# A change to a kernel

A Trainium2 kernel in raw Bass. Each change is traced through the code before it is run; then its result is given, and at the end why.

## The inputs

From the reference program:

~~~python
kernel_name = 'mk_vit_tower_d2_tok_img1024_r4_e839d7'
~~~

The reference program's inputs, by name, type and shape:

~~~text
x: float32 [16, 3, 96, 96]
L0_tok_ln1_w: float32 [768]
L0_tok_ln1_b: float32 [768]
L0_tok_lin_w: float32 [768, 256]
L0_tok_lin_b: float32 [256]
L0_tok_ln2_w: float32 [256]
L0_tok_ln2_b: float32 [256]
L0_tok_pos_embedding: float32 [1, 37, 256]
L0_tok_cls_token: float32 [1, 1, 256]
L0_attn_Wq: float32 [256, 256]
L0_attn_bq: float32 [256]
L0_attn_Wkv: float32 [32, 256]
L0_attn_bkv: float32 [32]
L0_attn_Wo: float32 [256, 256]
L0_attn_bo: float32 [256]
L0_ffn_gate_w: float32 [256, 8]
L0_ffn_gate_bias: float32 [8]
L0_ffn_w_gate: float32 [8, 256, 128]
L0_ffn_w_up: float32 [8, 256, 128]
L0_ffn_w_down: float32 [8, 128, 256]
L0_ffn_sw_gate: float32 [256, 256]
L0_ffn_sw_up: float32 [256, 256]
L0_ffn_sw_down: float32 [256, 256]
L1_attn_Wq: float32 [256, 256]
L1_attn_bq: float32 [256]
L1_attn_Wk: float32 [256, 256]
L1_attn_Wv: float32 [256, 256]
L1_attn_bv: float32 [256]
L1_attn_Wo: float32 [256, 256]
L1_attn_bo: float32 [256]
L1_attn_lna_w: float32 [256]
L1_attn_lnc_w: float32 [16]
L1_attn_lnd_w: float32 [16]
L1_attn_Wlq: float32 [16, 16]
L1_attn_blq: float32 [16]
L1_attn_Wlk: float32 [16, 16]
L1_attn_blk: float32 [16]
L1_attn_Wlv: float32 [16, 16]
L1_attn_blv: float32 [16]
L1_attn_temp: float32 []
L1_attn_threshold: float32 []
L1_attn_factor: float32 []
L1_ffn_w_gate: float32 [768, 256]
L1_ffn_w_up: float32 [768, 256]
L1_ffn_w_down: float32 [256, 768]
~~~

## The kernel

This version passes the check below. Parts that the changes do not touch are left out, as marked.

~~~python
from contextlib import ExitStack
import concourse.bass as bass
from concourse import mybir
F32 = mybir.dt.float32
ALU = mybir.AluOpType
ACT = mybir.ActivationFunctionType
AX = mybir.AxisListType
P = 128
B = 16
NG = 6
T = NG * NG + 1
PS = 16
NC = 3
D = 256
KD = D // P
HD = 16
NH = 8
NT = B * T
TT = 5
LAST = NT - (TT - 1) * P
NP = TT * P
# ... lines 22 to 29 left out
NE = 8
EI = 128
NX = NE + 2
FI = 768
FC = FI // P
FN = FC * NT
# ... lines 36 to 48 left out
TF = 2 * NH
CF = B * TF
# ... lines 51 to 57 left out
PK = 2 * NC
# ... lines 59 to 62 left out
def fills():
    def channel(c, gs=range(2)):
        f.extend((("xp", 2 * c + half, g), "act") for g in gs for half in range(2))
    f = [(("ln",), "act")]
    f.extend((("ad", t), "act") for t in range(TT))
    channel(0)
    f.append((("cs",), "act"))
    channel(1, (0,))
    f.append((("mr",), "act"))
    f.append((("cr",), "dve"))
    channel(1, (1,))
    channel(2)
    f.append((("rt",), "rates"))
    f.extend((("y", t), "dve") for t in range(TT))
    f.extend((("wT", n), "act") for n in ("q0", "o0"))
    f.append((("wkvT",), "act"))
    f.append((("xT", 0, 0), "act"))
    f.append((("bq",), "act"))
    f.append((("wl",), "dve"))
    f.append((("wn",), "dve"))
    f.extend((("xT", 0, i), "act") for i in (1, 2))
# ... lines 84 to 105 stand in the diff
                f.append((("d", min(e - 1, NE), i), "dve"))
    f.append((("fw", 0), "act"))
    f.append((("xT", 2, 0), "act"))
    f.append((("xT", 2, 1), "late"))
    f.append((("fw", 1), "act"))
# ... lines 111 to 142 stand in the diff
        if a < 3:
            f.extend((("nc", "q", a + 1, u), "dve") for u in us)
# ... lines 145 to 150 stand in the diff
    f.append((("mx", 0), "dve"))
    f.extend((("ga", o, c), "act") for o in range(FC) for c in range(2))
    f.append((("mx", 1), "dve"))
    f.extend((("up", c), "act") for c in range(len(UC)))
    f.extend((("mx", n), "dve") for n in (2, 3, 4))
    f.extend((("dn", t), "dve") for t in range(TT))
    return f
FILLS = fills()
FILL = {key: n for n, (key, _) in enumerate(FILLS)}
assert len(FILL) == len(FILLS)
ROOTS = ["image", *(("embedded", t) for t in range(2))]
for _t in range(2, TT):
    ROOTS.extend((("placed", _t - 2), ("embedded", _t)))
ROOTS.extend(("placed", _t) for _t in range(TT - 2, TT))
ROOTS.extend(("ffn", "latent", "late", "first"))
ROOT = {key: n + 1 for n, key in enumerate(ROOTS)}
# ... lines 167 to 169 left out
for _who in ("act", "dve", "rates", "values", "late"):
    for _n, _key in enumerate(k for k, w in FILLS if w == _who):
# ... lines 172 to 176 left out
CONSTANT_OF = (2, 6, 9, 7, 10, 0, 1, 5)
def build(nc, i, out):
    with ExitStack() as ctx:
        def sb(name, *shape):
            return ctx.enter_context(nc.sbuf_tensor(name, list(shape), F32))
        def sem(name):
            return ctx.enter_context(nc.semaphore(name))
        QK = CB * KW
        VX = 6 * 3 * 2 * 2 * HD
        XI = NC * PS * NG * PS
        BIG = XI + PK * NT + 3 * KD * NE * EI
        big = sb("big", P, BIG)
        small = sb("small", P, 2 * VX + 3 * FC * D)
        probs = big[:, 0:2 * RT * SLOTS * T].rearrange("p (u t s k) -> p u t s k", u=2, t=RT, s=SLOTS)
        assert 2 * RT * SLOTS * T <= 2 * QK
        vals = small[:, 0:VX].rearrange("p (g s h d) -> p g s h d", g=6, s=3, h=2)
        at = [0]
        def cut(region, n):
            at[0] += n
            return region[:, at[0] - n:at[0]]
        img = cut(big, XI)
        patT = cut(big, PK * NT).rearrange("p (k t) -> p k t", k=PK)
        patT_bt = patT.rearrange("p k (t b) -> p k b t", b=B)
        w_eg = cut(big, KD * NE * EI).rearrange("p (k e i) -> p k e i", k=KD, e=NE)
        w_eu = cut(big, KD * NE * EI).rearrange("p (k e i) -> p k e i", k=KD, e=NE)
        w_sg = cut(big, KD * D).rearrange("p (k i) -> p k i", k=KD)
        w_su = cut(big, KD * D).rearrange("p (k i) -> p k i", k=KD)
        k_two, k_three = (cut(big, KD * D).rearrange("p (k n) -> p k n", k=KD) for _ in range(2))
        assert at[0] <= BIG and at[0] - 2 * KD * D >= KD * B * P * 3
        at[0] = 2 * QK
        w_ed = cut(big, NE * D).rearrange("p (e n) -> p e n", e=NE)
        w_sd = cut(big, KD * D).rearrange("p (k n) -> p k n", k=KD)
        assert at[0] <= XI + PK * NT
        at[0] = 0
        fkeys = [cut(big, KD * B * P).rearrange("p (u m h k) -> p u m h k", u=2, m=B, h=NH) for _ in range(3)]
        at[0] = 0
        gate = cut(big, FC * NT)
        up = cut(big, FC * NT)
        sig = cut(big, FC * NT)
        sig_int = cut(big, FC * NT // 2).bitcast(U16)
        gate_int, up_int, silu_int = (v.bitcast(I32) for v in (gate, up, sig))
        at[0] = 0
        raw = {n: cut(small, KD * D).rearrange("p (o i) -> p o i", o=KD) for n in ("q0", "o0")}
        raw_kv = cut(small, D)
        raw.update({n: cut(small, KD * D).rearrange("p (o i) -> p o i", o=KD) for n in ("v1", "o1", "q1", "k1")})
        at[0] = 2 * VX
        fraw = [cut(small, FC * D) for _ in range(3)]
        assert PK * D == FC * D and 2 * VX + FC * D >= at[0] - 2 * FC * D
        lin_w = fraw[2].rearrange("p (k n) -> p k n", k=PK)
        at[0] = 0
        fvalsT = cut(small, KD * B * P).rearrange("p (u m n) -> p u m n", u=2, m=B)
        h = sb("h", P, TT, D)
        xn = sb("xn", P, TT, D)
        xT = sb("xT", P, KD, NP)
        att = sb("att", P, KD * NP)
        attT = att[:, :].rearrange("p (k t) -> p k t", k=KD)
        wT = {n: sb("wT_" + n, P, KD, D) for n in raw}
        composed = {"q": wT["q1"], 1: wT["k1"], 2: k_two, 3: k_three}
        wkvT = sb("wkvT", P, KD, 2, HD)
        fT = [sb("fT0", P, KD, FI), sb("fT1", P, KD, FI), sb("fT2", P, FC, D)]
        patches = [v[0:96, :, :].rearrange("p a b -> p (a b)").rearrange("p (n e) -> p n e", n=NG) for v in fT]
# ... lines 238 to 247 left out
        cur = sb("cur", P, B // 2 * D)
        turned_heads = cur[:, 0:2 * CF].rearrange("p (u t) -> p u t", u=2)
        xc = xT[:, :, 0:CF].rearrange("p k (u t) -> p k u t", u=2)
        v_tok = cur[:, 4 * CF:6 * CF].rearrange("p (u n) -> p u n", u=2)
        at[0] = 0
        ln_rows = cut(cur, PV // 2)[0:4, :]
        mean_row, c_row = cut(cur, D), cut(cur, D)
        ln_cols = cut(cur, 4 * NC).rearrange("p (c v k) -> p c v k", c=NC, v=2)
        col_sums = cut(cur, D)
        ln_spread = cut(cur, PK * P).rearrange("p (k m) -> p k m", k=PK)
        of_group = cut(cur, TT * NG).rearrange("p (t w) -> p t w", t=TT)
        rtok = cut(cur, TT)
        hid = cur[:, 0:3 * NT].rearrange("p (n t) -> p n t", n=3)
        passes = sb("passes", P, NG * D)
        pass_out = [passes[:, n * KD * CF:(n + 1) * KD * CF].rearrange("p (k t) -> p k t", k=KD) for n in range(2)]
        q_base = passes[:, 4 * CF:6 * CF].rearrange("p (u t) -> p u t", u=2)
        squares_n = qT[:, 0:2 * CF].rearrange("p (u t) -> p u t", u=2)
# ... lines 265 to 267 left out
        cen_all = sb("cen", P, NR * CF)
# ... lines 269 to 271 left out
        sqr_all = sb("sqr", P, NR * CF)
        sqr = sqr_all[:, :].rearrange("p (n t) -> p n t", n=NR)
        r_lin, r_ln2w = (sqr_all[:, n * D:(n + 1) * D] for n in range(2))
        rsd_all = sb("rsd", P, NR * CF)
        rsd = rsd_all[:, :].rearrange("p (n t) -> p n t", n=NR)
        token_all = rsd_all[:, 0:NP]
        token_of = rsd_all[0:TR, 0:NT].rearrange("p (t b) -> p b t", b=B)
        cmpa, cmpb = (rsd_all[:, n * TT * NE * NE:(n + 1) * TT * NE * NE].rearrange(
# ... lines 280 to 293 left out
        ident = sb("ident", P, P)
# ... lines 295 to 309 left out
        wlT = sb("wlT", P, 11, P)
        bl = sb("bl", P, 4)
        cst = sb("cst", P, 16)
        c_heads, c_into_q, c_keys, c_q1 = (cst[:, 0:6].rearrange("p (a f) -> p a f", f=KD), cst[:, 6:10].rearrange("p (a f) -> p a f", f=KD),
                                           cst[:, 10:13], cst[:, 13:15])
        cst_parts = sb("cst_parts", P, len(CONSTANT_OF), 6)
        biases = sb("biases", P, 6)
# ... lines 317 to 333 left out
        logits = probs_all[0:NE, 0:NP]
        sc = sb("sc", P, TT, NE)
# ... lines 336 to 347 left out
        emptied_by = {"act": sem("act_emptied"), "dve": sem("dve_emptied"), "rates": sem("rates_emptied"),
                      "values": sem("values_emptied"), "late": sem("late_emptied")}
# ... lines 350 to 375 left out
        keys_rooted = sem("keys_rooted")
        keys_normed_dve = sem("keys_normed_dve")
# ... lines 378 to 402 left out
        q_bias_ready = sem("q_bias_ready")
        constants_ready = sem("constants_ready")
        def filled(eng, key):
            eng.wait_ge(bank_filled, FILL[key] + 1)
        def emptied(eng, key):
            who, nth = NTH[key]
            eng.wait_ge(emptied_by[who], nth)
        def bank_of(key):
            return banks[FILL[key] % 8]
        def take(eng, key):
            filled(eng, key)
            return bank_of(key)
# ... lines 415 to 420 left out
        def _(sp):
# ... lines 422 to 467 left out
            for t in range(TT):
                n = P if t < TT - 1 else LAST
                emptied(sp, ("dn", t))
                sp.dma_start(ot[t * P // B:(t * P + n) // B], h[0:n, t, :]).then_inc(out_stored, 16)
            sp.wait_ge(out_stored, 16 * TT)
        @block.gpsimd
        def _(pool):
# ... lines 475 to 486 left out
            pool.tensor_copy(token_of, row_of.unsqueeze(1).to_broadcast([TR, B, T])).then_inc(tokens_ready, 1)
# ... lines 488 to 580 left out
            for u in range(2):
                pool.wait_ge(keys_normed_dve, u + 1)
# ... lines 583 to 588 left out
            for a in (2, 3):
                for u in range(2):
                    pool.wait_ge(keys_rooted, KEYS[a, u] + 1)
# ... lines 592 to 599 left out
        def _(act):
# ... lines 601 to 605 left out
            def empty(ins):
                ins.then_inc(emptied_by["act"], 1)
# ... lines 608 to 615 left out
            def inverse_root(rows, cols, scale=1.0, bias=eps_c):
                roots[0] += 1
                act.wait_ge(var_ready, roots[0])
                link(act.activation(var[0:rows, cols], mv[0:rows, cols, 1], ACT.Ln, scale=scale, bias=bias[0:rows, 0:1]))
                act.activation(rstd[0:rows, cols], var[0:rows, cols], ACT.Exp, scale=-0.5).then_inc(rstd_ready, 1)
# ... lines 621 to 641 left out
            def attn_weight(n):
                b = take(act, ("wT", n))
                empty(act.copy(wT[n].rearrange("p k o -> p (k o)"), b[:, :]))
            def powers(n):
                b = take(act, ("pw", n))
                empty(act.copy(wlT[:, 5 + 3 * n:8 + 3 * n, :].rearrange("p m n -> p (m n)"), b[:, 0:3 * P]))
# ... lines 648 to 659 left out
            def turned(n, scales=None, js=range(3)):
                for j in js:
                    b = take(act, ("xT", n, j))
                    tiles = 2 if j < 2 else 1
                    for k in range(KD):
                        dst = xT[:, k, 2 * j * P:(2 * j + tiles) * P].rearrange("p (t c) -> p t c", c=P)
                        src = b[:, 0:tiles * D].rearrange("p (t k c) -> p t k c", k=KD, c=P)[:, :, k, :]
                        if scales is None:
                            ins = act.copy(dst, src)
                        else:
                            ins = act.mul(dst, src, scales[:, k:k + 1])
                    empty(ins)
            root_of("placed", TT - 2)
            def tokens_turned(j):
                b = take(act, ("xT", 0, j))
                tiles, ts = (2, 2 * P // B) if j < 2 else (1, LAST // B)
                for k in range(KD):
# ... lines 677 to 680 left out
                    else:
                        ins = act.copy(dst, b[:, k * P:k * P + LAST].rearrange("p (t b) -> p t b", b=B))
# ... lines 683 to 685 left out
            empty(act.copy(bqh[:, :], b[:, 0:2 * NH]))
# ... lines 687 to 704 left out
            def probs_turned(u, t):
                b = take(act, ("PT", u, t))
                n = min(P, R - t * P)
                empty(act.copy(probsT[u][:, :, t * P:t * P + n], b[0:G3, 0:3 * P].rearrange("p (g r) -> p g r", g=3)[:, :, 0:n]))
            def heads_out(u, g):
                b = take(act, ("PV", u, g))
                m = CB * u + 4 * g
                empty(act.copy(attT[:, :, 0:NT].rearrange("p i (t b) -> p b i t", b=B)[:, m:m + 4],
# ... lines 713 to 728 left out
            for g in range(2):
                heads_out(1, g)
            def weight_turned(n):
# ... lines 732 to 755 stand in the diff
                        b = take(act, ("g", e, c))
# ... lines 757 to 762 stand in the diff
            b = take(act, ("xT", 2, 0))
            empty(act.mul(xT[:, 0, 0:CF].rearrange("p (b t) -> p t b", t=TF),
                          b[:, 0:CF].rearrange("p (t b) -> p t b", b=B), c_lna[:, 0:1]))
            weight_turned(1)
            act.wait_ge(constants_ready, 1)
            act.wait_ge(scales_in_use, 1)
            us = range(2)
            def keys_squared_(a, u):
                b = take(act, ("nc", "k", a, u))
                bias = c_keys[:, a - 1:a]
                if a > 1:
                    act.activation(cen[:, KEYS[a, u] - 2, :], b[:, 0:CF], ACT.Identity, bias=bias)
                if a == 3:
                    act.wait_ge(keys_rooted, KEYS[1, u] + 1)
                empty(act.activation(sqr[:, KEYS[a, u] % NR, :], b[:, 0:CF], ACT.Square, bias=bias))
            def keys_root(a, u):
                b = take(act, ("nv", a, u))
                v = rsd[:, KEYS[a, u] % NR, :]
                if a == 3:
                    act.wait_ge(keys_normed_dve, u + 1)
                empty(act.activation(v, b[:, 0:CF], ACT.Ln, bias=eps_c[:, 0:1]))
                emptied(act, ("nv", a, u))
                act.activation(v, v, ACT.Exp, scale=-0.5).then_inc(keys_rooted, 1)
# ... lines 786 to 794 left out
            def queries_root(a):
# ... lines 796 to 799 left out
                empty(act.activation(v, b[:, 0:2 * B], ACT.Ln, bias=eps_c[:, 0:1]))
# ... lines 801 to 805 left out
            def fprobs_turned(a, u):
                if a > 1:
                    filled(act, ("O", a - 1, u))
                else:
                    act.wait_ge(pads_cleared, 1)
                b = take(act, ("fPT", a, u))
                for f in range(KD):
                    ins = act.copy(fprobsT[:, u, TF + f * CF:TF + (f + 1) * CF].rearrange("p (b c) -> p b c", b=CB)[:, :, 0:TF],
                                   b[:, 0:CF].rearrange("p (b f t) -> p b f t", b=CB, f=KD)[:, :, f, :])
                empty(ins)
# ... lines 816 to 827 left out
                keys_squared_(1, u)
            for u in us:
                keys_root(1, u)
# ... lines 831 to 859 stand in the diff
                if a < 3:
                    for u in us:
                        next_base(a, u)
                if a == 2:
                    for j in (1, 2):
                        b = take(act, ("xT", 3, j))
# ... lines 866 to 871 stand in the diff
                    for u in us:
                        queries_squared(a + 1, u)
                if a == 1:
                    for u in us:
                        keys_root(3, u)
            for n in range(6, 9):
                weight_turned(n)
            inverse_root(P, slice(0, 2))
            act.preload_act_table(ACT.Sigmoid)
# ... lines 881 to 885 left out
            for o in range(FC):
                if o == FC - 1:
                    act.wait_ge(mx_ready, 2)
                for c in range(2):
                    b = take(act, ("ga", o, c))
                    empty(act.copy(gate[:, o * NT + c * HP:o * NT + (c + 1) * HP], b[:, 0:HP]))
            b = take(act, ("up", 0))
            empty(act.copy(up[:, 0:512], b[:, :]))
            emptied(act, ("up", 0))
            for n, (lo, hi) in enumerate(PARTS):
                act.wait_ge(gate_on_grid, n + 1)
                link(act.activation(sig[:, lo:hi], gate_int[:, lo:hi], ACT.Sigmoid, scale=qs[:, 1, 0:1]))
                act.activation(sig_int[:, lo:hi], sig[:, lo:hi], ACT.Identity, scale=SIG_STEPS).then_inc(sig_done, 1)
            act.wait_ge(up_scaled, 1)
            for c, (lo, hi) in enumerate(UC):
# ... lines 901 to 910 left out
        def _(dve):
# ... lines 912 to 922 left out
            def empty(ins):
                ins.then_inc(emptied_by["dve"], 1)
# ... lines 925 to 933 left out
            def make_table():
                dve.wait_ge(tokens_ready, 1)
                dve.tensor_reduce(table[0:TR, D + 1:DA], ident[0:TR, 1:T].rearrange("p (g w) -> p w g", g=NG), AX.X, ALU.add)
                dve.tensor_copy(table[0:TR, D:D + 1], ident[0:TR, T + 1:TR]).then_inc(table_ready, 1)
# ... lines 938 to 1008 left out
            ins.then_inc(emptied_by["rates"], 1)
# ... lines 1010 to 1020 left out
            def small_biases():
                b = take(dve, ("bl",))
                empty(dve.tensor_copy(bl[:, :], b[:, 0:4]))
                emptied(dve, ("bl",))
                dve.tensor_copy(biases[:, 0:2], c_bv1)
                dve.tensor_copy(biases[:, 2:4], bl[:, 2:4])
                dve.tensor_scalar(biases[:, 4:6], c_bq1, KSCALE, None, ALU.mult).then_inc(q_bias_ready, 1)
# ... lines 1028 to 1097 left out
            link(dve.tensor_reduce(image_rows16[:, :, :], ident.rearrange("p (j s k) -> p s k j", j=4, s=2), AX.X, ALU.add))
# ... lines 1099 to 1136 left out
            emptied(dve, ("bq",))
            for g in range(0, 6, 2):
                b = take(dve, ("q0", g))
# ... lines 1140 to 1146 stand in the diff
                v = vb.rearrange("p (u g) d -> p u g d", u=2)
                link(dve.memset(vb[64:G3, :, :], 0.0))
                link(dve.tensor_tensor(v[:, :, 0:2, :], b[0:G3, :, 0:2, :], bv[0:G3].to_broadcast([G3, 2, 2, HD]), ALU.add))
                ins = dve.tensor_tensor(v[0:2 * T, :, 2, :], b[0:2 * T, :, 2, :],
                                        bv_row[0:2 * T, :].unsqueeze(1).to_broadcast([2 * T, 2, HD]), ALU.add)
                ins.then_inc(emptied_by["values"], 1)
                dve.tensor_copy(first[:, 0:1], ident[0:T, 0:1]).then_inc(values_in, 1)
# ... lines 1154 to 1158 left out
                scores(1, j)
            values()
            for j in range(2, 4):
# ... lines 1162 to 1167 stand in the diff
                v = fraw[w].rearrange("p (n k) -> p n k", k=BLK)
                s_ = bs[:, w, :].unsqueeze(2).to_broadcast([P, FC * NB, BLK])
                i_ = bi[:, w, :].unsqueeze(2).to_broadcast([P, FC * NB, BLK])
# ... lines 1171 to 1173 left out
                elif step == 1:
                    link(dve.tensor_scalar(bs[:, w, :], bs[:, w, :], 1.0 / QWT, TINY, ALU.mult, ALU.max))
                    link(dve.reciprocal(bi[:, w, :], bs[:, w, :]))
                elif step == 2:
                    link(dve.tensor_tensor(v, v, i_, ALU.mult))
                elif step == 3:
                    link(dve.tensor_scalar(fraw[w], fraw[w], MAGIC, MAGIC, ALU.add, ALU.subtract))
# ... lines 1181 to 1184 left out
            emptied(dve, ("lgT",))
# ... lines 1186 to 1201 left out
            link(dve.tensor_tensor(sfc, sc[:, :, :], r_gb[:, :].unsqueeze(1).to_broadcast([P, TT, NE]), ALU.add))
# ... lines 1203 to 1207 left out
            top2(tmp, erk, NE)
# ... lines 1209 to 1212 left out
            link(dve.tensor_tensor(route[:, :, :], route[:, :, :], den.unsqueeze(2).to_broadcast([P, TT, NE]), ALU.mult))
# ... lines 1214 to 1263 left out
            add_expert(NE, (1,))
            b = take(dve, ("xT", 2, 1))
            dve.tensor_scalar(xT[:, 1, 0:CF].rearrange("p (b t) -> p t b", t=TF), b[:, 0:CF].rearrange("p (t b) -> p t b", b=B),
                              c_lna[:, 1:2], None, ALU.mult).then_inc(emptied_by["late"], 1)
            add_expert(NE, (2,))
            for j in (1, 2):
                emptied(dve, ("d", NE, j))
# ... lines 1271 to 1274 left out
            filled(dve, ("d", NE, 2))
            def padded(v, u):
                return v[:, u, TF:].rearrange("p (m t) -> p m t", t=2 * TF)[:, :, 0:TF]
            def queries(a, u):
                b = take(dve, ("nc", "q", a, u))
                if a == 1:
                    dst = queries_n[:, u, TF:].rearrange("p (f b t) -> p f b t", f=KD, t=2 * TF)[:, :, :, 0:TF]
                    empty(dve.tensor_tensor(dst, b[:, 0:CF].rearrange("p (f b t) -> p f b t", f=KD, t=TF),
                                            c_q1.unsqueeze(2).unsqueeze(3).to_broadcast([P, KD, CB, TF]), ALU.add))
                else:
                    dve.wait_ge(q_base_ready, 2 * (a - 2) + u + 1)
                    dve.wait_ge(q_squared, 2 * (a - 2) + u + 1)
                    empty(dve.tensor_tensor(padded(queries_n, u), b[:, 0:CF].rearrange("p (m t) -> p m t", t=TF),
                                            q_base[:, u, :].rearrange("p (m t) -> p m t", t=TF), ALU.add))
            def keys_over_heads(a, u):
                lo = POOL_HEADS[a - 1]
                dve.tensor_tensor(fkeys[a - 1][:, u, :, lo:NH, :],
                                  keys_n[:, u, 0:CF].rearrange("p (m k) -> p m k", m=B).unsqueeze(2).to_broadcast([P, B, NH - lo, TF]),
                                  k_w[:, a - 1, lo:NH].unsqueeze(1).unsqueeze(3).to_broadcast([P, B, NH - lo, TF]),
                                  ALU.mult).then_inc(fkeys_spread_dve, 1)
            def values_spread(u, j):
                b = take(dve, ("vr", u, j))
# ... lines 1297 to 1299 left out
            def convergence():
# ... lines 1301 to 1307 left out
                for f in range(KD):
                    v = pass_out[1][:, :, f * P:(f + 1) * P]
                    ins = dve.tensor_scalar(v, v, dfs[:, 3:4], c_late[:, f:f + 1], ALU.mult, ALU.add)
# ... lines 1311 to 1318 stand in the diff
                dve.scalar_tensor_tensor(out=keys_n[:, u, 0:CF], in0=b[:, 0:CF], scalar=c_keys[:, 0:1], in1=rsd[:, u, :],
# ... lines 1320 to 1327 stand in the diff
                b = take(dve, ("fS", a, u))[:, 0:CF].rearrange("p (n k) -> p n k", k=TF)
                v = fprobs[:, u, :].rearrange("p (n k) -> p n k", k=TF)
                link(dve.tensor_reduce(fmax[:, u, :], b, AX.X, ALU.max))
                link(dve.tensor_tensor(v, b, fmax[:, u, :].unsqueeze(2).to_broadcast([P, B, TF]), ALU.subtract))
            def rooted(a, u):
                dve.wait_ge(q_rooted, a)
                v = fprobs[:, u, :].rearrange("p (n k) -> p n k", k=TF)
                empty(dve.tensor_tensor(v, v, q_root[:, u, :].unsqueeze(2).to_broadcast([P, B, TF]), ALU.mult))
# ... lines 1336 to 1338 left out
            for a in (1, 2, 3):
                if a == 2:
                    dve.wait_ge(rstd_ready, ROOT["late"])
# ... lines 1342 to 1369 left out
                elif a == 2:
# ... lines 1371 to 1542 left out
        def _(pe):
# ... lines 1544 to 1547 left out
            def fill(key):
                n = FILL[key]
                assert n == at_fill[0], key
                at_fill[0] += 1
                if n >= 8:
                    emptied(pe, FILLS[n - 8][0])
                return banks[n % 8]
            def full(ins):
                ins.then_inc(bank_filled, 1)
# ... lines 1557 to 1559 left out
            def product(out_, pairs):
                for n, (a_, b_) in enumerate(pairs):
                    ins = pe.matmul(out_, a_, b_, start=(n == 0), stop=(n == len(pairs) - 1))
                return ins
# ... lines 1564 to 1612 left out
            def small_biases():
                ci = rep_i.rearrange("p h d -> p (h d)")
                cc_ = rep_c.rearrange("p h d -> p (h d)")
                b = fill(("bl",))
                for m, (n, c_) in enumerate(((0, cc_), (1, cc_), (2, ci), (1, ci))):
                    ins = product(b[:, m:m + 1], [(c_, blr[:, n:n + 1])])
                full(ins)
# ... lines 1620 to 1648 left out
            def attn_weight(n):
                b = fill(("wT", n))
                for k in range(KD):
                    for o in range(KD):
                        ins = pe.transpose(b[:, k * D + o * P:k * D + (o + 1) * P], raw[n][:, o, k * P:(k + 1) * P], ident[:, :])
                full(ins)
# ... lines 1655 to 1660 left out
            q_, k_, v_, nk, nv = range(5)
            def powers(n):
                b = fill(("pw", n))
                for m, (left, right) in enumerate(((nk, KEY_POWER[n]), (nv, (OWN, TWICE)[n]), (nv, (q_, INTO_Q[0])[n]))):
                    ins = product(b[:, m * P:(m + 1) * P], [(wlT[:, left, :], wlT[:, right, :])])
                full(ins)
# ... lines 1667 to 1673 left out
            def turn(n, ready, awake=0, js=range(3)):
                for j in js:
                    b = fill(("xT", n, j))
                    if j == js[0]:
                        keep_awake(b, awake)
                    for t in range(2 * j, min(2 * j + 2, TT)):
                        if n == 0 and t < TT - 2:
                            pe.wait_ge(xn_by_pool, t + 1)
                        else:
                            pe.wait_ge(xn_ready, ready + t + 1)
                        for k in range(KD):
                            at_ = (t % 2) * D + k * P
                            ins = pe.transpose(b[:, at_:at_ + P], xn[:, t, k * P:(k + 1) * P], ident[:, :])
                    full(ins)
# ... lines 1688 to 1718 left out
            def values_of_tokens():
                b = fill(("v0",))
                for u in range(2):
                    for g in range(3):
                        rows = (3 if g < 2 else 2) * T
                        at_ = CH * u + G3 * g
                        ins = product(b[0:rows, (3 * u + g) * HD:(3 * u + g + 1) * HD],
                                      [(xT[:, k, at_:at_ + rows], wkvT[:, k, 1, :]) for k in range(KD)])
                full(ins)
            def attention_scores(u):
                bs_ = [fill(("S", u, j)) for j in range(4)]
                for t in range(RT):
                    for s in range(2):
                        for j in range(4):
                            rows = slice(32 * j, 32 * j + HD)
# ... lines 1734 to 1739 left out
            def probs_turned(u):
# ... lines 1741 to 1743 left out
                for t in range(RT):
                    b = fill(("PT", u, t))
                    for g in range(3):
                        ins = pe.transpose(b[0:G3, g * P:(g + 1) * P],
                                           probs[:, u, t, 3 * g:3 * g + 3, :].rearrange("p s k -> p (s k)"), ident[:, :])
# ... lines 1749 to 1765 left out
            def project(n, w, js=range(3)):
                for j in js:
                    b = fill(("wo", n, j))
                    for t in range(2 * j, min(2 * j + 2, TT)):
                        rows = P if t < TT - 1 else LAST
# ... lines 1771 to 1787 stand in the diff
            project(0, wT["o0"])
            def weight_turned(n):
                w, j = n // 3, n % 3
                pe.wait_ge(fw_ready, w + 1)
                b = fill(("fw", n))
                for x in range(2):
                    for o in range(2):
                        if w < 2:
                            src = fraw[w][:, (2 * j + o) * D + x * P:(2 * j + o) * D + (x + 1) * P]
                        else:
# ... lines 1798 to 1828 stand in the diff
                emptied(pe, ("u", e if e < NE else e + 1, 1))
                for j in range(3):
                    b = fill(("d", e, j))
                    for t in range(2 * j, min(2 * j + 2, TT)):
                        rows = P if t < TT - 1 else LAST
                        ins = product(b[0:rows, (t % 2) * D:(t % 2 + 1) * D],
# ... lines 1835 to 1845 stand in the diff
                            columns(("g", e, c), lambda k: w_sg[:, k, part_], cols_)
                            columns(("u", e, c), lambda k: w_su[:, k, part_], cols_)
                if 1 <= e <= NE or e == NX:
                    down(min(e - 1, NE))
            weight_turned(0)
            latent = [fill(("xT", 2, k)) for k in range(KD)]
            for t in range(2):
                pe.wait_ge(xn_ready, XN_LATENT + t + 1)
                for k in range(KD):
                    ins = pe.transpose(latent[k][:, t * P:(t + 1) * P], xn[:, t, k * P:(k + 1) * P], ident[:, :])
                    if t:
                        full(ins)
            weight_turned(1)
# ... lines 1859 to 1861 left out
            xf = xT[:, :, 0:CF].rearrange("p k (b t) -> p k b t", t=TF)
            def projection(key, w):
                u = key[-1]
                b = fill(key)
                for f in range(KD):
                    ins = product(b[:, f * P:(f + 1) * P].rearrange("p (b t) -> p b t", t=TF),
                                  [(w[:, k, f * P:(f + 1) * P], xf[:, k, u * CB:(u + 1) * CB, 0:TF]) for k in range(KD)])
                full(ins)
            def variance(a, u):
                emptied(pe, ("nc", "k", a, u))
                b = fill(("nv", a, u))
                full(product(b[:, 0:CF], [(mean_m.rearrange("p h d -> p (h d)"), sqr[:, KEYS[a, u] % NR, :])]))
            def values_by_key(u, js):
                for j in js:
                    b = fill(("vr", u, j))
                    rows = slice(32 * j, 32 * j + 32)
                    for s in range(2):
                        ins = product(b[:, s * D:(s + 1) * D], [(image_rows[rows, s, :, :].rearrange("p h k -> p (h k)"), v_tok[rows, u, :])])
                    full(ins)
            def logits_of(a, u):
# ... lines 1882 to 1885 left out
                for im in range(CB):
                    g, n = im % 4, im // 4
                    ins = product(b[32 * g:32 * g + 32, n * P:(n + 1) * P],
# ... lines 1889 to 1892 left out
            def query_variance(a):
                b = fill(("fV", a))
                for u in us:
                    pe.wait_ge(q_squared, 2 * (a - 1) + u + 1)
                    for n in range(2):
                        ins = product(b[:, u * B + n * NH:u * B + (n + 1) * NH],
                                      [(squares_n[:, u, n * P:(n + 1) * P], mean_m[:, :, 0])])
                full(ins)
            def heads_through(a, u, m):
                b = fill(("out", a, u))
                full(product(b[:, 0:CF], [(wlT[:, m, :], turned_heads[:, u, :])]))
# ... lines 1904 to 1923 stand in the diff
                logits_of(a, 0)
# ... lines 1925 to 1940 stand in the diff
                    for n in range(2):
# ... lines 1942 to 1947 stand in the diff
                if a == 3:
                    pe.wait_ge(df_ready, 1)
                    b = fill(("df",))
                    full(product(b[:, 0:1], [(ones[:, :], dfs[:, 0:1])]))
                for u in us:
                    emptied(pe, ("fPT", a, u))
                    if a == 1:
                        emptied(pe, ("vr", u, 3))
# ... lines 1956 to 1958 left out
                    for im in range(CB):
                        g, n = im % 4, im // 4
                        ins = product(b[32 * g:32 * g + 32, n * P:(n + 1) * P],
                                      [(fprobsT[:, u, 32 * m + TF * (1 - f):32 * m + TF * (1 - f) + 32], fvalsT[:, u, 2 * im + f, :])
                                       for f, m in ((0, im), (1, CB + im))])
# ... lines 1964 to 1969 stand in the diff
                    for n in range(2):
                        ins = pe.transpose(b[:, n * P:(n + 1) * P], fheads[:, u, n * P:(n + 1) * P], ident[:, :])
                    full(ins)
                if a < 3:
                    for u in us:
                        emptied(pe, ("OT", a, u))
                        b = fill(("nc", "q", a + 1, u))
                        full(product(b[:, 0:CF], [(wlT[:, INTO_Q[a - 1], :], turned_heads[:, u, :])]))
                if a == 1:
                    for u in us:
                        variance(3, u)
# ... lines 1981 to 1986 stand in the diff
            for n in range(6, 9):
                weight_turned(n)
            def maximum(n, awake=0):
# ... lines 1990 to 1992 left out
                full(pe.transpose(b[:, 0:P], mx[:, n:n + 1].to_broadcast([P, P]), ident[:, :]))
            turn(3, XN_FIRST, awake=8, js=(0,))
            maximum(0)
            for o in range(FC):
                for c in range(2):
                    columns(("ga", o, c), lambda k: fT[0][:, k, o * P:(o + 1) * P], slice(c * HP, (c + 1) * HP),
                            2 if (o, c) == (0, 0) else None)
            maximum(1, awake=4)
            for c, (lo, hi) in enumerate(UC):
                b = fill(("up", c))
                at_ = lo
                while at_ < hi:
                    o, t = divmod(at_, NT)
                    n = min(hi - at_, NT - t)
                    ins = product(b[:, at_ - lo:at_ - lo + n],
                                  [(fT[1][:, k, o * P:(o + 1) * P], xT[:, k, t:t + n]) for k in range(KD)])
# ... lines 2009 to 2012 left out
            for t in range(TT):
# ... lines 2014 to 2017 left out
                for o in range(FC):
                    if o == 0:
                        pe.wait_ge(o_ready, t + 2 if t else 1)
                    if t == 0 and o == FC // 2:
                        pe.wait_ge(o_ready, 2)
                    ins = pe.matmul(b[0:rows, 0:D], gate[:, o * NT + t * P:o * NT + t * P + rows], fT[2][:, o, :],
                                    start=(o == 0), stop=(o == FC - 1))
# ... lines 2025 to 2049 left out
~~~

## The check

Each version is built for the chip and then run in the instruction-level simulator with its race detector on. The run must end, and the outputs must be finite and agree with the reference within bounds. A version can fail by a data race, a semaphore race, a deadlock, NaN or inf, wrong values, a read of memory that it has not written, or a refusal by the build. The simulator fills memory that was never written with NaN and refuses most reads of bytes that still belong to an earlier tile. The race detector takes semaphore waits and drains, with what follows from them, as order. Queue order serves between TensorE's matmuls and transposes, except in the row-tile case below; on another engine it does not order a compute instruction's write after an earlier compute instruction's read, whatever the distance. It also counts as data races, when nothing orders them, two engines on one PSUM bank and 32-partition quadrant, reads included; two matmuls from different row tiles of one tiling mode into one bank and quadrant; and two Pool instructions in which different Q7 cores both read or both write the same 16 partitions, the cores being counted from each operand's start partition. A wait on an engine's compute instruction covers its earlier compute instructions. Most reads of SBUF or PSUM bytes last written under another tensor's name are refused, padding included.

## Change 1, to the kernel above

~~~diff
--- before.py
+++ after.py
@@ -84,22 +84,27 @@
     f.append((("k0",), "dve"))
     for g in range(6):
         f.append((("q0", g), "act" if g % 2 else "dve"))
-    f.append((("bl",), "dve"))
     f.extend((("S", u, j), "dve") for u in range(2) for j in range(4))
     f.append((("v0",), "values"))
+    f.append((("bl",), "dve"))
     for u in range(2):
         f.extend((("PT", u, t), "act" if u == 0 or t % 2 == 0 else "dve") for t in range(RT))
         f.extend((("PV", u, g), "act") for g in range(2))
+    f.append((("pw", 0), "act"))
     f.extend((("wo", 0, j), "dve") for j in range(3))
-    f.extend((key, "act") for key in (("pw", 0), ("wc", "q"), ("pw", 1), ("wc", 1), ("wc", 2), ("wc", 3), ("cst",)))
+    f.extend((key, "act") for key in (("wc", "q"), ("pw", 1), ("wc", 1), ("wc", 2)))
     for i in range(3):
         f.append((("xT", 1, i), "act"))
+    f.append((("wc", 3), "act"))
     f.extend((("lg", c), "act") for c in range(2))
-    f.append((("lgT",), "act"))
     for e in range(NX + 1):
+        if e == 1:
+            f.append((("cst",), "late"))
         if e < NX:
             for c in range(2):
                 f.append((("g", e, c), "act"))
+                if (e, c) == (0, 0):
+                    f.append((("lgT",), "late"))
                 f.append((("u", e, c), "dve"))
         if 1 <= e <= NE or e == NX:
             for i in range(3):
@@ -111,32 +116,34 @@
     us = range(2)
     f.extend((("nc", "k", 1, u), "act") for u in us)
     for u in us:
+        f.append((("nv", 1, u), "act"))
         f.append((("nc", "q", 1, u), "dve"))
-        f.append((("nv", 1, u), "act"))
     f.append((("wT", "v1"), "act"))
-    f.extend((("fw", n), "act") for n in (2, 3, 4, 5))
-    f.append((("wT", "o1"), "act"))
     f.extend((("nc", "k", 2, u), "act") for u in us)
-    f.extend((("vt", u), "act") for u in us)
     for a in (1, 2, 3):
         f.append((("fS", a, 0), "dve"))
         f.append((("fV", a), "act"))
         f.append((("fS", a, 1), "dve"))
         if a == 1:
+            f.extend((("vt", u), "act") for u in us)
             f.extend((("vr", 0, j), "dve") for j in range(4))
-            f.extend((("vr", 1, j), "act" if j < 2 else "dve") for j in range(4))
         else:
             f.extend((("out", a - 1, u), "act") for u in us)
         if a == 2:
             f.extend((("xT", 3, i), "late") for i in (1, 2))
+        if a == 3:
+            f.extend((("fw", n), "late") for n in (2, 3))
         f.extend((("fPT", a, u), "act") for u in us)
         if a == 1:
+            f.extend((("vr", 1, j), "act" if j < 2 else "dve") for j in range(4))
             f.extend((("nv", 2, u), "act") for u in us)
         if a == 1:
             f.append((("nc", "k", 3, 0), "act"))
         if a == 3:
             f.append((("df",), "dve"))
         f.extend((("O", a, u), "dve") for u in us)
+        if a > 1:
+            f.append((("wT", "o1") if a == 2 else ("fw", 4), "late"))
         if a == 1:
             f.append((("nc", "k", 3, 1), "act"))
         f.extend((("OT", a, u), "dve") for u in us)
@@ -145,6 +152,7 @@
         if a == 1:
             f.extend((("nv", 3, u), "act") for u in us)
     f.extend((("out", 3, u), "dve") for u in us)
+    f.append((("fw", 5), "late"))
     f.append((("wo", 1, 0), "dve"))
     f.extend((("fw", n), "act") for n in range(6, 9))
     f.append((("xT", 3, 0), "act"))
@@ -732,24 +740,23 @@
                 w, j = n // 3, n % 3
                 b = take(act, ("fw", n))
                 if w < 2:
-                    empty(act.copy(fT[w][:, :, j * D:(j + 1) * D], b[:, :].rearrange("p (k o) -> p k o", k=KD)))
+                    act.copy(fT[w][:, :, j * D:(j + 1) * D], b[:, :].rearrange("p (k o) -> p k o", k=KD)).then_inc(
+                        emptied_by["late" if 2 <= n <= 5 else "act"], 1)
                 else:
                     empty(act.copy(fT[2][:, 2 * j:2 * j + 2, :], b[:, :].rearrange("p (c o) -> p c o", c=2)))
             powers(0)
             composed_weights("q")
+            inverse_root(P, slice(0, TT))
             powers(1)
             composed_weights(1)
             composed_weights(2)
-            inverse_root(P, slice(0, TT))
+            turned(1)
             composed_weights(3)
-            b = take(act, ("cst",))
-            empty(act.copy(cst_parts.rearrange("p s v -> p (s v)"), b[:, 0:6 * len(CONSTANT_OF)]))
-            turned(1)
             for c in range(2):
                 b = take(act, ("lg", c))
                 empty(act.copy(logits[:, c * NP // 2:(c + 1) * NP // 2], b[0:NE, 0:NP // 2]))
             b = take(act, ("lgT",))
-            empty(act.activation(sc.rearrange("p t e -> p (t e)"), b[:, 0:TT * NE], ACT.Sigmoid))
+            act.activation(sc.rearrange("p t e -> p (t e)"), b[:, 0:TT * NE], ACT.Sigmoid).then_inc(emptied_by["late"], 1)
             for e in range(NX + 1):
                 if e < NX:
                     for c in range(2):
@@ -757,6 +764,9 @@
                         if e:
                             emptied(act, ("u", e - 1, c))
                         empty(act.activation(silu[:, c, :], b[:, 0:HP], ACT.Silu))
+                if e == 0:
+                    b = take(act, ("cst",))
+                    act.copy(cst_parts.rearrange("p s v -> p (s v)"), b[:, 0:6 * len(CONSTANT_OF)]).then_inc(emptied_by["late"], 1)
             act.preload_act_table_set("natural_log_exp_and_others")
             inverse_root(P, slice(0, 2), 1.0 + EPS, eps2_c)
             weight_turned(0)
@@ -831,29 +841,29 @@
             for u in us:
                 queries_squared(1, u)
             attn_weight("v1")
-            for n in (2, 3, 4, 5):
-                weight_turned(n)
-            attn_weight("o1")
             for u in us:
                 keys_squared_(2, u)
             inverse_root(P, slice(2, TT))
-            for u in us:
-                b = take(act, ("vt", u))
-                empty(act.copy(v_tok[:, u, :], b[:, 0:CF]))
             for a in (1, 2, 3):
                 queries_root(a)
+                if a == 1:
+                    for u in us:
+                        b = take(act, ("vt", u))
+                        empty(act.copy(v_tok[:, u, :], b[:, 0:CF]))
                 if a > 1:
                     for u in us:
                         passed(a - 1, u)
                 for u in us:
                     exponentials(a, u)
+                for u in us:
+                    fprobs_turned(a, u)
+                if a == 3:
+                    for n in (2, 3, 4, 5):
+                        weight_turned(n)
                 if a == 1:
                     for j in range(2):
                         b = take(act, ("vr", 1, j))
                         empty(act.copy(fvalsT[:, 1, 4 * j:4 * j + 4, :].rearrange("p m c -> p (m c)"), b[:, :]))
-                for u in us:
-                    fprobs_turned(a, u)
-                if a == 1:
                     for u in us:
                         keys_root(2, u)
                     keys_squared_(3, 0)
@@ -866,6 +876,8 @@
                         tiles = 2 if j < 2 else 1
                         act.copy(xT[:, :, 2 * j * P:(2 * j + tiles) * P].rearrange("p k (t c) -> p k t c", c=P),
                                  b[:, 0:tiles * D].rearrange("p (t k c) -> p k t c", k=KD, c=P)).then_inc(emptied_by["late"], 1)
+                    b = take(act, ("wT", "o1"))
+                    act.copy(wT["o1"].rearrange("p k o -> p (k o)"), b[:, :]).then_inc(emptied_by["late"], 1)
                 if a == 1:
                     keys_squared_(3, 1)
                 if a < 3:
@@ -1140,7 +1152,6 @@
                 ns = slice(3 * g, 3 * g + 3)
                 empty(dve.tensor_tensor(qT_bth[:, ns], b[:, 0:12 * T].rearrange("p (n b t) -> p n b t", n=3, b=4),
                                         bqh[:, ns].unsqueeze(2).unsqueeze(3).to_broadcast([P, 3, 4, T]), ALU.add))
-            small_biases()
             def values():
                 b = take(dve, ("v0",))[:, 0:6 * HD].rearrange("p (u g d) -> p u g d", u=2, g=3)
                 bv = bv_row[:, :].unsqueeze(1).unsqueeze(1)
@@ -1162,6 +1173,7 @@
                 scores(1, j)
             for j in range(4):
                 row_sums(1, j)
+            small_biases()
             for t in range(1, RT, 2):
                 probs_turned(1, t)
             def dequantise(w, step):
@@ -1311,8 +1323,6 @@
                 link(ins)
             dve.wait_ge(constants_ready, 1)
             dve.wait_ge(pads_cleared, 1)
-            for u in us:
-                queries(1, u)
             def keys_normed(u):
                 dve.wait_ge(keys_rooted, u + 1)
                 b = bank_of(("nc", "k", 1, u))
@@ -1320,8 +1330,11 @@
                                          op0=ALU.add, op1=ALU.mult).then_inc(keys_normed_dve, 1)
                 dve.wait_ge(keys_normed_dve, u + 1)
                 keys_over_heads(1, u)
-            for u in us:
-                keys_normed(u)
+            queries(1, 0)
+            keys_normed(0)
+            dve.wait_ge(keys_rooted, 2)
+            queries(1, 1)
+            keys_normed(1)
             def softmax_into(a, u):
                 if a > 1:
                     filled(dve, ("fPT", a - 1, u))
@@ -1771,17 +1784,19 @@
                         ins = product(b[0:rows, (t % 2) * D:(t % 2 + 1) * D],
                                       [(attT[:, k, t * P:t * P + rows], w[:, k, :]) for k in range(KD)])
                     full(ins)
-            small_biases()
             emptied(pe, ("k0",))
             for g in range(6):
                 emptied(pe, ("q0", g))
             attention_scores(0)
             attention_scores(1)
             values_of_tokens()
+            small_biases()
             probs_turned(0)
             attention_values(0)
             probs_turned(1)
             attention_values(1)
+            emptied(pe, ("wn",))
+            powers(0)
             for u in range(2):
                 for x in range(2):
                     emptied(pe, ("PV", u, x))
@@ -1798,31 +1813,31 @@
                             src = fraw[w][:, o * FI + (2 * j + x) * P:o * FI + (2 * j + x + 1) * P]
                         ins = pe.transpose(b[:, x * D + o * P:x * D + (o + 1) * P], src, ident[:, :])
                 full(ins)
-            emptied(pe, ("bl",))
-            powers(0)
             composed_weights("q", "q1", q_)
             emptied(pe, ("pw", 0))
             powers(1)
             composed_weights(1, "k1", KEY_POWER[0])
             composed_weights(2, "k1", KEY_POWER[1])
+            turn(1, TT)
             emptied(pe, ("pw", 1))
             composed_weights(3, "k1", KEY_POWER[2])
-            b = fill(("cst",))
-            pe.wait_ge(q_bias_ready, 1)
-            for n, m in enumerate(CONSTANT_OF):
-                ins = product(b[:, 6 * n:6 * n + 6], [(wlT[:, m, :], biases[:, :])])
-            full(ins)
-            turn(1, TT)
             for c in range(2):
                 emptied(pe, ("xT", 1, 1 + c))
                 b = fill(("lg", c))
                 full(product(b[0:NE, 0:NP // 2], [(gate_w[:, k, :], xT[:, k, c * NP // 2:(c + 1) * NP // 2]) for k in range(KD)]))
-            b = fill(("lgT",))
-            for c in range(2):
-                emptied(pe, ("lg", c))
-            for t in range(TT):
-                ins = pe.transpose(b[:, t * NE:(t + 1) * NE], logits[:, t * P:(t + 1) * P], ident[0:NE, 0:NE])
-            full(ins)
+            def logits_turned():
+                b = fill(("lgT",))
+                for c in range(2):
+                    emptied(pe, ("lg", c))
+                for t in range(TT):
+                    ins = pe.transpose(b[:, t * NE:(t + 1) * NE], logits[:, t * P:(t + 1) * P], ident[0:NE, 0:NE])
+                full(ins)
+            def constants():
+                b = fill(("cst",))
+                pe.wait_ge(q_bias_ready, 1)
+                for n, m in enumerate(CONSTANT_OF):
+                    ins = product(b[:, 6 * n:6 * n + 6], [(wlT[:, m, :], biases[:, :])])
+                full(ins)
             pe.wait_ge(moe_in, 16 * 8)
             def down(e):
                 parts = [(e % 3, w_ed[:, e, :])] if e < NE else [(e % 3, w_sd[:, 0, :]), ((e + 1) % 3, w_sd[:, 1, :])]
@@ -1835,11 +1850,15 @@
                                       [(hid[:, s_, t * P:t * P + rows], w) for s_, w in parts])
                     full(ins)
             for e in range(NX + 1):
+                if e == 1:
+                    constants()
                 if e < NX:
                     for c in range(2):
                         cols_ = slice(c * HP, (c + 1) * HP)
                         if e < NE:
                             columns(("g", e, c), lambda k: w_eg[:, k, e, :], cols_)
+                            if (e, c) == (0, 0):
+                                logits_turned()
                             columns(("u", e, c), lambda k: w_eu[:, k, e, :], cols_)
                         else:
                             part_ = slice((e - NE) * P, (e - NE + 1) * P)
@@ -1904,20 +1923,14 @@
             for u in us:
                 projection(("nc", "k", 1, u), composed[1])
             for u in us:
+                variance(1, u)
                 projection(("nc", "q", 1, u), composed["q"])
-                variance(1, u)
             attn_weight("v1")
-            weight_turned(2)
             for u in us:
-                pe.wait_ge(keys_normed_dve, u + 1)
-                weight_turned(3 + u)
-            weight_turned(5)
-            attn_weight("o1")
-            for u in us:
+                if u:
+                    pe.wait_ge(keys_normed_dve, 1)
                 projection(("nc", "k", 2, u), composed[2])
-            emptied(pe, ("wT", "v1"))
-            for u in us:
-                pe.wait_ge(keys_normed_dve, u + 1)
+            def values_by_token(u):
                 b = fill(("vt", u))
                 full(product(b[:, 0:CF], [(xc[:, k, u, :], wT["v1"][:, k, :]) for k in range(KD)]))
             for a in (1, 2, 3):
@@ -1925,16 +1938,21 @@
                 query_variance(a)
                 logits_of(a, 1)
                 if a == 1:
+                    emptied(pe, ("wT", "v1"))
+                    for u in us:
+                        values_by_token(u)
                     for u in us:
                         emptied(pe, ("vt", u))
                     pe.wait_ge(image_rows_ready, 1)
-                    for u in us:
-                        values_by_key(u, range(4))
+                    values_by_key(0, range(4))
                 else:
                     for u in us:
                         heads_through(a - 1, u, (OWN, TWICE)[a - 2])
                 if a == 2:
                     turn(3, XN_LATE - 2, js=(1, 2))
+                elif a == 3:
+                    for n in (2, 3):
+                        weight_turned(n)
                 for u in us:
                     pe.wait_ge(fexp_done, 2 * (a - 1) + u + 1)
                     b = fill(("fPT", a, u))
@@ -1942,6 +1960,7 @@
                         ins = pe.transpose(b[:, n * P:(n + 1) * P], fprobs[:, u, n * P:(n + 1) * P], ident[:, :])
                     full(ins)
                 if a == 1:
+                    values_by_key(1, range(4))
                     for u in us:
                         variance(2, u)
                     projection(("nc", "k", 3, 0), composed[3])
@@ -1964,6 +1983,10 @@
                     full(ins)
                 if a == 1:
                     projection(("nc", "k", 3, 1), composed[3])
+                elif a == 2:
+                    attn_weight("o1")
+                else:
+                    weight_turned(4)
                 for u in us:
                     emptied(pe, ("O", a, u))
                     b = fill(("OT", a, u))
@@ -1981,6 +2004,8 @@
             for u in us:
                 emptied(pe, ("OT", 3, u))
                 heads_through(3, u, THRICE)
+            weight_turned(5)
+            emptied(pe, ("wT", "o1"))
             for u in us:
                 emptied(pe, ("out", 3, u))
             project(1, wT["o1"], (0,))
~~~

### Trace

1. Hunk by hunk.
- fills(): `bl` goes after `v0`; `pw 0` before `wo`; `wc 3` after `xT 1`; `lgT`, `cst`, `fw 2..5` and `wT o1` become "late"; `vt` and `vr 1` go into a = 1, with `vr 1` after `fPT`; `o1` moves to a = 2, `fw 2..4` to a = 3, and `fw 5` after `out 3`.
- ACT: the same moves; `inverse_root` is earlier; increments for the late keys go to `emptied_by["late"]`; `fprobs_turned` now precedes the `vr` copies into `fvalsT`.
- DVE: `small_biases` is later; `queries` and `keys_normed` are interleaved.
- PE: the same order of fills; `emptied(pe, ("wn",))` replaces `("bl",)`; several `keys_normed_dve` waits go.

2. Do the "late" counts match their increments? FILLS gives lgT 1, cst 2, xT 2 1 = 3, xT 3 1 = 4, xT 3 2 = 5, o1 6, fw 2..5 = 7..10. ACT runs lgT, cst, then (DVE) xT 2 1, then ACT xT 3 1/2, o1 and fw 2..5. DVE's increment follows `take` of a bank filled many banks after cst; refilling cst's bank needed cst emptied. ACT's xT 3 increments likewise lie far past xT 2 1. One order of increments.

3. Does the moved `bl` block anything? Back from PT(1,·): with CB·T = 8·37 = 296 rows there are 3 row tiles, so after eight S come v0, bl, PT(0,0..2), PV(0,0..1), PT(1,0..2). PT(1,2) needs `bl` emptied, eight fills back. DVE calls `small_biases()` before its `probs_turned(1, t)`, and PE fills `bl` before PT(0,0). No cycle. `powers(0)` reads wlT entries from `wl` and `wn`; `emptied(pe, ("wn",))` orders both, since DVE empties `wl` first.

4. lgT and cst. ACT takes lgT before g(0,0); PE fills g(0,0), lgT, u(0,0) without needing g(0,0) emptied. For cst, eight fills back is wc 3 (u01, g01, u00, lgT, g00, lg1, lg0, wc3), which ACT has emptied before lg. ACT copies cst after two silus that wait for nothing further at e = 0. The consumer of `cst_parts` is in left-out lines. No cycle shows in the printed ones.

5. a = 1, the `vr` copies. What orders ACT's writes to `fvalsT[:, 1, ...]` before the PE reads? Before the change ACT ran `vr(1,0)`, `vr(1,1)` and then `fprobs_turned`, so `emptied(pe, ("fPT", a, u))` covered both copies, a wait on an engine's compute instruction covering its earlier compute instructions. After the change ACT runs fPT(1,0), fPT(1,1), vr(1,0), vr(1,1). The PE waits before O(1,1) are `emptied(pe, ("fPT", 1, 1))`, which now precedes the copies, and `emptied(pe, ("vr", 1, 3))`, which counts DVE.

6. Can the bank wait stand in? Fill order: fPT0, fPT1, vr10, vr11, vr12, vr13, nv20, nv21, nck30, O0, O1. For O0, eight back is fPT1. For O1, eight back is vr10. So ACT's count is known through vr10 only. vr11 is needed only by the next fill, nck31, which comes after the O loop. For nv20 eight back is vr02, for nv21 vr03, for nck30 fPT0; `variance(2, u)` waits on `nc k 2`, earlier still on ACT.

7. Which bytes are those? `vr(1,1)` writes `fvalsT[:, 1, 4:8, :]`. The O matmuls at u = 1 read `fvalsT[:, u, 2 * im + f, :]`; im = 2 and 3 read m = 4..7. An ACT write in SBUF and a PE read of the same bytes have no wait between them in the printed lines. DVE emptying vr(1,3) says nothing of ACT: both only waited on `bank_filled`, and the Trainium skill's overview says engines run in parallel and meet only through semaphores. PE lines 1956-1958 are left out; no printed line closes this.

8. Do the late `o1` and `fw` transposes still find their sources? `raw` is cut from `small` at 0: q0 0-512, o0 512-1024, raw_kv to 1280, v1 to 1792, o1 1792-2304, q1 to 2816, k1 to 3328. `fvalsT` is cut from `small` at 0 with length 2·16·128 = 4096: u = 0 is 0-2048, u = 1 is 2048-4096. ACT's vr(1,0) writes `fvalsT[:, 1, 0:4]`, columns 2048-2560. `attn_weight("o1")` at a = 2 reads raw o1 at 1792-2304, after that write. PE's later bank waits pass those ACT increments, so here the overwrite is ordered: the transposed o1 holds values rather than weights.

9. The same for fw. `fraw[0]` begins at 2·VX = 2304 and spans 1536, `fraw[1]` is 3840-5376. fw 2 reads 3328-3840 and fw 3 reads 3840-4352 at a = 3, while `fvalsT` u = 1 reaches 4096. Before the change these transposes came ahead of every `fvalsT` write. All views share the tensor `small`, so no other-name refusal applies, and the contents are finite. The output would be wrong.

10. DVE interleave: `keys_normed(0)` waits for keys_rooted 1, `queries(1, 1)` waits for 2. PE fills nv(1,0), q0, nv(1,1), q1 with no wait on DVE in between; ACT roots both. No cycle there.

11. Weighing: the overwritten o1 and fw sources are certain, ordered, finite wrong values, seen only when outputs are compared. The missing order between ACT's vr(1,1) and PE's O(1,1) is met earlier, at a = 1, and the detector judges by order rather than by luck of timing. The forecast is a data race on `fvalsT` reported first, with wrong values behind it.

Verdict before the run: it fails with a data race (chance of passing: 4 in 100).

### Result

The version failed with a data race.

~~~text
PsumBankConflict: PSUM bank conflict (core 0): PE WRITE(bank3) and the earlier DVE READ(bank3) both use PSUM bank 3, partitions 0-31, and nothing orders them: the earlier instruction is DVE instruction #293 and engine PE is only synchronized with DVE instructions through #291.
Prior Instruction I-1367 : DVE TensorScalarPtr wait:S[keys_rooted]>=2 out=[dt.float32@keys_n_set+296:[[592, 128], [1, 256]]] in=[dt.float32@bank3_set:[[512, 128], [1, 256]], dt.float32@cst_set+10:[[16, 128], [1, 1]], dt.float32@rsd_set+256:[[1024, 128], [1, 256]]] op0=AluOpType.add reverse0=False op1=AluOpType.mult reverse1=False apply_transpose=False is_tensor_scalar_addr=False is_scalar_tensor_tensor=True is_tensor_tensor_scan=False negate_second_output=False  update:S[keys_normed_dve]++1
Current Instruction I-2751 :  PE Matmult wait:S[act_emptied]>=78 out=[dt.float32@bank3_set:[[512, 32], [1, 128]]] in=[dt.float32@big_set:[[14304, 128], [1, 128]], dt.float32@queries_n_set+16:[[1056, 128], [1, 32]]] start_tensor_calc=True stop_tensor_calc=False tile_size=(128, 32) tile_position=(0, 0) 
~~~

## Trying a fix

PE's matmul of `logits_of(1, 0)` writes bank 3 while DVE #293, `keys_normed(1)`, may still read it. In fill order ("nc", "k", 1, 1) is followed eight fills later by ("fS", 1, 0). The fill waits only for ACT's emptying, act_emptied 78; DVE reads the same bank again through `bank_of`, and PE knows DVE through #291. Narrowing the PE waits to `keys_normed_dve` 1 dropped count 2. A repair can supply it before the bank's next fill. Steps 5 to 9 name two more slips: ACT's copy of vr(1, 1) is unordered before O(1, 1), and `fvalsT` overwrites raw o1 and the sources of fw 2 and 3. Those three transposes go ahead of all `vr` fills; fw 4 and 5 read past column 4096 and stay late.

~~~diff
--- before.py
+++ after.py
@@ -121,4 +121,6 @@
     f.append((("wT", "v1"), "act"))
     f.extend((("nc", "k", 2, u), "act") for u in us)
+    f.extend((("fw", n), "late") for n in (2, 3))
+    f.append((("wT", "o1"), "act"))
     for a in (1, 2, 3):
         f.append((("fS", a, 0), "dve"))
@@ -132,6 +134,4 @@
         if a == 2:
             f.extend((("xT", 3, i), "late") for i in (1, 2))
-        if a == 3:
-            f.extend((("fw", n), "late") for n in (2, 3))
         f.extend((("fPT", a, u), "act") for u in us)
         if a == 1:
@@ -143,6 +143,6 @@
             f.append((("df",), "dve"))
         f.extend((("O", a, u), "dve") for u in us)
-        if a > 1:
-            f.append((("wT", "o1") if a == 2 else ("fw", 4), "late"))
+        if a == 3:
+            f.append((("fw", 4), "late"))
         if a == 1:
             f.append((("nc", "k", 3, 1), "act"))
@@ -844,4 +844,7 @@
             for u in us:
                 keys_squared_(2, u)
+            for n in (2, 3):
+                weight_turned(n)
+            attn_weight("o1")
             inverse_root(P, slice(2, TT))
             for a in (1, 2, 3):
@@ -859,5 +862,5 @@
                     fprobs_turned(a, u)
                 if a == 3:
-                    for n in (2, 3, 4, 5):
+                    for n in (4, 5):
                         weight_turned(n)
                 if a == 1:
@@ -877,6 +880,4 @@
                         act.copy(xT[:, :, 2 * j * P:(2 * j + tiles) * P].rearrange("p k (t c) -> p k t c", c=P),
                                  b[:, 0:tiles * D].rearrange("p (t k c) -> p k t c", k=KD, c=P)).then_inc(emptied_by["late"], 1)
-                    b = take(act, ("wT", "o1"))
-                    act.copy(wT["o1"].rearrange("p k o -> p (k o)"), b[:, :]).then_inc(emptied_by["late"], 1)
                 if a == 1:
                     keys_squared_(3, 1)
@@ -1931,4 +1932,8 @@
                     pe.wait_ge(keys_normed_dve, 1)
                 projection(("nc", "k", 2, u), composed[2])
+            pe.wait_ge(keys_normed_dve, 2)
+            for n in (2, 3):
+                weight_turned(n)
+            attn_weight("o1")
             def values_by_token(u):
                 b = fill(("vt", u))
@@ -1951,7 +1956,4 @@
                 if a == 2:
                     turn(3, XN_LATE - 2, js=(1, 2))
-                elif a == 3:
-                    for n in (2, 3):
-                        weight_turned(n)
                 for u in us:
                     pe.wait_ge(fexp_done, 2 * (a - 1) + u + 1)
@@ -1973,4 +1975,5 @@
                     if a == 1:
                         emptied(pe, ("vr", u, 3))
+                        emptied(pe, ("vr", u, 1))
                         if u:
                             pe.wait_ge(values_masked, 2)
@@ -1984,7 +1987,5 @@
                 if a == 1:
                     projection(("nc", "k", 3, 1), composed[3])
-                elif a == 2:
-                    attn_weight("o1")
-                else:
+                elif a == 3:
                     weight_turned(4)
                 for u in us:
~~~

The wait for count 2 stands before fw 2, now the first fill after ("nc", "k", 1, 1) in bank 3. Transposing o1, fw 2 and fw 3 before any `vr` fill saves their sources, and the added wait counts ACT's vr(1, 1). The late order becomes lgT, cst, xT 2 1, fw 2, fw 3, xT 3 1 and 2, fw 4, fw 5, as ACT and DVE run it. Risk: left-out lines that lean on bank distances. A pass is somewhat more likely than not. Chance of passing: 66 in 100.

The patched version passed the check.

The pass confirms the missing order, which the wait before `weight_turned(2)` supplies; it was not run on a chip. It gives up moving o1, fw 2 and fw 3 into the loop over `a`: they move only behind the two k 2 fills. It keeps fw 4 and 5 where change 1 put them. The try's "is unordered before O(1, 1)" is not shown: its diff prints another wait there, `pe.wait_ge(values_masked, 2)`, and what raises that semaphore is left out, so the added `vr` wait may be redundant. Neither that wait nor the earlier transposes were tested alone.

## Why change 1 failed

Emptying a bank covers only the engine that counts it and what that engine had waited for; the refill must also be ordered, directly or through other waits, after a later reader on another engine. In the kernel before the change, `weight_turned(3 + u)` took the two reused banks, each behind `pe.wait_ge(keys_normed_dve, u + 1)`.

That two engines must not access one bank and 32-partition quadrant at the same time is the rule of the Trainium skill's PSUM page. A chip has no order here either: the outcome can be a collision, or overwritten keys if PE comes first (not run).

The trace in hindsight. Right outcome, wrong cause: steps 5 to 7 and 11 blamed `fvalsT`, resting on left-out lines. Step 5's list of the PE waits before O(1,1) is incomplete: the fix's diff also prints `pe.wait_ge(values_masked, 2)` there. Step 11's "data race on `fvalsT` reported first" is false: a PSUM bank conflict was. The run stopped before those reads, and the patched version's added wait leaves that doubt unsettled.

Step 10 checked `keys_normed` for a cycle only, not its bank read. Its "with no wait on DVE in between" is false: filling nv(1,0) and q(1,0) waits, eight back, on `d` NE 1 and 2, both DVE.

Step 1 says that `vr 1` goes into a = 1, which is false: it stood there before, and only moved behind `fPT`. Step 3's "3 row tiles" is false too. By the printed fills, 78 is the place of k(1,1) among the ACT keys only with five row tiles, so PT(1,0), not PT(1,2), waits for `bl`. Its finding of no cycle stands.

Steps 8 and 9, the overwritten o1 and fw sources, recount correctly, though the failing run did not reach that comparison. In the patched version these sources are transposed before the `vr` fills.

To carry over. When fills are moved in a rotating PSUM bank list, or waits between them are dropped, recount which fill next takes each bank that a second engine also reads, and check that this fill is ordered after that reader, directly or through other waits, since the `emptied` count follows only the engine that raises it.
